# A change to a kernel

A Trainium2 kernel in Tile for eight cores. Each change is traced through the code before it is run; then its result is given, and at the end why.

## The inputs

From the reference program:

~~~python
kernel_name = 'mk_xattn_ffn_d1_seqx_r4_3cdfb0'
~~~

The reference program's inputs, by name, type and shape, before any split over the cores:

~~~text
x: bfloat16 [128, 128, 256]
ctx_1024: bfloat16 [128, 128, 256]
L0_xattn_Wq: bfloat16 [256, 256]
L0_xattn_bq: bfloat16 [256]
L0_xattn_Wk: bfloat16 [256, 256]
L0_xattn_bk: bfloat16 [256]
L0_xattn_Wv: bfloat16 [256, 256]
L0_xattn_bv: bfloat16 [256]
L0_xattn_Wo: bfloat16 [256, 256]
L0_xattn_bo: bfloat16 [256]
L0_ffn_W1: bfloat16 [256, 128]
L0_ffn_b1: bfloat16 [128]
L0_ffn_W2: bfloat16 [128, 8]
L0_ffn_b2: bfloat16 [8]
L0_ffn_expert_W: bfloat16 [8, 256, 256]
L0_ffn_expert_b: bfloat16 [8, 256]
~~~

## The kernel

This version passes the check below.

~~~python
import concourse.tile as tile
import concourse.bass as bass
from concourse import mybir
dt = mybir.dt
F32, F16, BF = dt.float32, dt.float16, dt.bfloat16
A = mybir.AluOpType
AF = mybir.ActivationFunctionType
PSUM = bass.MemoryType.PSUM
DRAM = bass.MemoryType.DRAM
AX = mybir.AxisListType
NG = 8
GS = 2
NT = GS * 128
EPS = 1e-5
def input_shard_spec():
    sh = (("core_a", "core_b", "hbm"), None, None)
    return {"x": sh, "ctx_1024": sh}
def kernel(tc, ins, outs):
    nc = tc.nc
    V, S, P, T = nc.vector, nc.scalar, nc.gpsimd, nc.tensor
    x, ctx, out = ins["x"], ins["ctx_1024"], outs[0]
    W = lambda k: ins[k][:]
    with (
        tc.tile_pool(name="const", bufs=1) as cp,
        tc.tile_pool(name="io", bufs=1) as io,
        tc.tile_pool(name="work", bufs=2) as wk,
        tc.tile_pool(name="ps", bufs=1, space=PSUM) as psp,
        tc.tile_pool(name="dram", bufs=2, space=DRAM) as dp,
    ):
        S.preload_act_table_set("natural_log_exp_and_others")
        BANKS = {"a": 2, "s": 4, "r": 1, "f": 1}
        def ps(shape=(128, 512), d=F32, name="ps", tag="a"):
            return psp.tile(list(shape), d, name=name, tag=tag, bufs=BANKS[tag])
        def xload(eng, src, g, name):
            t = io.tile([128, GS, 256], BF, name=f"{name}{g}")
            eng.dma_start(out=t[:], in_=src[GS * g:GS * g + GS].rearrange("n t d -> t n d"))
            return t
        def wload(eng, key, name):
            t = cp.tile([128, 2, W(key).shape[1]], BF, name=name)
            eng.dma_start(out=t[:], in_=W(key).rearrange("(k p) n -> p k n", p=128))
            return t
        xs, cs = [xload(nc.sync, x, 0, "x")], [xload(nc.scalar, ctx, 0, "c")]
        wk_ = wload(nc.sync, "L0_xattn_Wk", "wk")
        wq = wload(nc.scalar, "L0_xattn_Wq", "wq")
        cols = cp.tile([128, 2, 2], BF, name="cols")
        for i, k in enumerate(("L0_xattn_bq", "L0_xattn_bk")):
            nc.gpsimd.dma_start(out=cols[:, i, :], in_=W(k).rearrange("(h p) -> p h", p=128))
        rows = cp.tile([1, 2, 256], BF, name="rows")
        for i, k in enumerate(("L0_xattn_bv", "L0_xattn_bo")):
            nc.gpsimd.dma_start(out=rows[:, i, :], in_=W(k).rearrange("(o n) -> o n", o=1))
        wv = wload(nc.sync, "L0_xattn_Wv", "wv")
        wo = wload(nc.sync, "L0_xattn_Wo", "wo")
        for g in range(1, 3):
            xs.append(xload(nc.sync, x, g, "x"))
            cs.append(xload(nc.sync, ctx, g, "c"))
        w1 = wload(nc.sync, "L0_ffn_W1", "w1")
        w2 = cp.tile([128, 8], F32, name="w2")
        w2b = cp.tile([128, 8], BF, name="w2b")
        nc.sync.dma_start(out=w2b[:], in_=W("L0_ffn_W2")[:, :])
        b1b = cp.tile([128, 128], BF, name="b1b")
        nc.gpsimd.dma_start(out=b1b[:], in_=W("L0_ffn_b1").partition_broadcast(128))
        b2b = cp.tile([128, 8], BF, name="b2b")
        nc.gpsimd.dma_start(out=b2b[:], in_=W("L0_ffn_b2").partition_broadcast(128))
        eb = cp.tile([16, 256], BF, name="eb")
        V.memset(eb[:], 0.0)
        nc.gpsimd.dma_start(out=eb[0:8], in_=W("L0_ffn_expert_b")[:, :])
        we = cp.tile([128, 2, 8, 256], BF, name="we")
        for k in range(2):
            nc.sync.dma_start(out=we[:, k], in_=W("L0_ffn_expert_W")[:, 128 * k:128 * k + 128, :].rearrange("e p n -> p e n"))
        for g in range(3, NG):
            xs.append(xload(nc.sync, x, g, "x"))
            cs.append(xload(nc.sync, ctx, g, "c"))
        ones = cp.tile([128, 128], F16, name="ones")
        P.memset(ones[:], 1.0)
        idf = cp.tile([128, 128], F16, name="idf")
        P.affine_select(out=idf[:], in_=ones[:], pattern=[[1, 128]], compare_op=A.is_equal, fill=0.0, base=0, channel_multiplier=-1)
        idb = cp.tile([128, 128], BF, name="idb")
        V.tensor_copy(out=idb[:], in_=idf[:])
        rvb = cp.tile([128, 128], BF, name="rvb")
        P.affine_select(out=rvb[:], in_=ones[:], pattern=[[1, 128]], compare_op=A.is_equal, fill=0.0, base=-127, channel_multiplier=1)
        tri = cp.tile([128, 128], F16, name="tri")
        P.affine_select(out=tri[:], in_=ones[:], pattern=[[1, 128]], compare_op=A.is_ge, fill=0.0, base=0, channel_multiplier=-1)
        md0 = cp.tile([128, 64], F16, name="md0")
        P.affine_select(out=md0[0:64], in_=ones[0:64, 0:64], pattern=[[1, 64]], compare_op=A.is_ge, fill=0.0, base=0, channel_multiplier=-1)
        P.affine_select(out=md0[64:128], in_=ones[64:128, 0:64], pattern=[[1, 64]], compare_op=A.is_ge, fill=0.0, base=-63, channel_multiplier=1)
        meo = cp.tile([128, 2], F32, name="meo")
        pidx = cp.tile([128, 1], dt.int32, name="pidx")
        P.iota(pidx[:], pattern=[[0, 1]], base=0, channel_multiplier=1)
        V.tensor_scalar(out=pidx[:], in0=pidx[:], scalar1=16, scalar2=None, op0=A.bitwise_and)
        V.tensor_scalar(out=meo[:, 1:2], in0=pidx[:], scalar1=1.0 / 16, scalar2=None, op0=A.mult)
        V.tensor_scalar(out=meo[:, 0:1], in0=meo[:, 1:2], scalar1=-1.0, scalar2=1.0, op0=A.mult, op1=A.add)
        cen = cp.tile([128, 2, 128], BF, name="cen")
        V.tensor_scalar(out=cen[:, 0, :], in0=idf[:], scalar1=-1.0 / 256, scalar2=None, op0=A.add)
        V.memset(cen[:, 1, :], -1.0 / 256)
        inv256 = cp.tile([128, 2], F16, name="inv256")
        V.memset(inv256[:], 1.0 / 256)
        rev8 = cp.tile([128, 8], F32, name="rev8")
        P.iota(rev8[:], pattern=[[-1, 8]], base=8, channel_multiplier=0, allow_small_or_imprecise_dtypes=True)
        onr = cp.tile([1, NT], BF, name="onr")
        V.memset(onr[:], 1.0)
        epst = cp.tile([128, 1], F32, name="epst")
        V.memset(epst[:], EPS)
        V.tensor_copy(out=w2[:], in_=w2b[:])
        bias = cp.tile([128, 2, 2], F32, name="bias")
        V.tensor_copy(out=bias[:], in_=cols[:])
        bias1 = cp.tile([128, 2, 2], F32, name="bias1")
        V.tensor_scalar(out=bias1[:], in0=bias[:], scalar1=1.0, scalar2=None, op0=A.add)
        vps = []
        for i in range(3):
            vp = cp.tile([128, GS, 8, 64], F16, name=f"vp{i}")
            P.memset(vp[:], 0.0)
            vps.append(vp)
        w1h = cp.tile([128, 2, 128], F16, name="w1h")
        w1l = cp.tile([128, 2, 128], F16, name="w1l")
        wec = cp.tile([128, 2, 8, 256], F16, name="wec")
        def prep_w1():
            pw = ps(name="pw1", tag="f")
            for m in range(2):
                for k in range(2):
                    T.matmul(pw[:, 128 * m:128 * m + 128], lhsT=cen[:, 0 if k == m else 1, :], rhs=w1[:, k, :], start=(k == 0), stop=(k == 1), skip_group_check=True)
            pv = pw[:, 0:256].rearrange("p (k n) -> p k n", k=2)
            yield
            S.activation(w1h[:], pv, AF.Copy)
            V.tensor_tensor(out=w1l[:], in0=pv, in1=w1h[:], op=A.subtract)
        def prep_we():
            for m in range(2):
                for e in range(0, 8, 2):
                    pw = ps(name="pwe", tag="f")
                    for k in range(2):
                        T.matmul(pw[:], lhsT=cen[:, 0 if k == m else 1, :], rhs=we[:, k, e:e + 2, :], start=(k == 0), stop=(k == 1))
                    yield
                    S.activation(wec[:, m, e:e + 2, :], pw[:].rearrange("p (e n) -> p e n", e=2), AF.Copy)
        every = [io.tile([128, 8, GS * 256], BF, name=f"every{g}") for g in range(NG)]
        def store(g):
            ov = out.rearrange("(r g n) t d -> g n t r d", r=8, g=NG)
            ev = every[g][:].rearrange("t r (n d) -> t n r d", n=GS)
            for n in range(GS):
                nc.sync.dma_start(out=ov[g, n], in_=ev[:, n])
        state = [dict() for _ in range(NG)]
        def phase_a(g):
            d = state[g]
            xt, ct = xs[g], cs[g]
            st = wk.tile([128, GS, 6], F32, name="st")
            for n in range(GS):
                V.bn_stats(out=st[:, n, :], in_=xt[:, n, :])
            sm = wk.tile([128, 8, GS], F32, name="sm")
            V.tensor_tensor(out=sm[:, 0], in0=st[:, :, 1], in1=st[:, :, 4], op=A.add)
            V.tensor_tensor(out=sm[:, 1], in0=st[:, :, 1], in1=st[:, :, 4], op=A.subtract)
            V.tensor_tensor(out=sm[:, 2], in0=st[:, :, 2], in1=st[:, :, 5], op=A.add)
            V.tensor_scalar(out=sm[:, 0], in0=sm[:, 0], scalar1=0.5, scalar2=None, op0=A.mult)
            V.tensor_tensor(out=sm[:, 1], in0=sm[:, 1], in1=sm[:, 1], op=A.mult)
            V.scalar_tensor_tensor(out=sm[:, 3], in0=sm[:, 1], scalar=64.0, in1=sm[:, 2], op0=A.mult, op1=A.add)
            S.activation(sm[:, 4], sm[:, 3], AF.Ln, bias=epst[:], scale=1.0 / 256)
            S.activation(sm[:, 5], sm[:, 4], AF.Exp, scale=-0.5)
            xn = wk.tile([128, GS, 256], F16, name="xn")
            for n in range(GS):
                V.tensor_scalar(out=xn[:, n, :], in0=xt[:, n, :], scalar1=sm[:, 0, n:n + 1], scalar2=sm[:, 5, n:n + 1], op0=A.subtract, op1=A.mult)
            yield
            tpc = ps((128, 2, NT), BF, "tpc")
            for n in range(GS):
                for h in range(2):
                    T.transpose(tpc[:, h, 128 * n:128 * n + 128], ct[:, n, 128 * h:128 * h + 128], (rvb if n % 2 else idb)[:])
            cT = wk.tile([128, 2, NT], BF, name="cT")
            S.activation(cT[:], tpc[:], AF.Copy)
            tpx = ps((128, 2, NT), F16, "tpx")
            for n in range(GS):
                for h in range(2):
                    T.transpose(tpx[:, h, 128 * n:128 * n + 128], xn[:, n, 128 * h:128 * h + 128], idf[:])
            xnT = wk.tile([128, 2, NT], F16, name="xnT")
            V.tensor_copy(out=xnT[:], in_=tpx[:])
            qk = wk.tile([128, 4, NT], F16, name="qk")
            for b, src, w in ((1, cT, wk_), (0, xnT, wq)):
                pq = ps((128, 2, NT), F32, name="pq")
                ee = wk.tile([128, 2, NT], F16, name="ee")
                yield
                for h in range(2):
                    for k in range(2):
                        T.matmul(pq[:, h], lhsT=w[:, k, 128 * h:128 * h + 128], rhs=src[:, k, :], start=(k == 0), stop=(k == 1), skip_group_check=True)
                    S.activation(ee[:, h, :], pq[:, h], AF.Exp, bias=bias[:, b, h:h + 1])
                V.tensor_scalar(out=ee[:], in0=ee[:], scalar1=1.0, scalar2=None, op0=A.min)
                for h in range(2):
                    V.scalar_tensor_tensor(out=qk[:, 2 - 2 * b + h, :], in0=pq[:, h], scalar=bias1[:, b, h:h + 1], in1=ee[:, h, :], op0=A.add, op1=A.max)
            d.update(qk=qk)
            yield
            vp = vps[g % 3]
            pv = ps(name="pv")
            for n in range(GS):
                o = pv[:, 256 * n:256 * n + 256]
                for k in range(2):
                    T.matmul(o, lhsT=cT[:, k, 128 * n:128 * n + 128], rhs=wv[:, k, :], start=(k == 0), stop=False, skip_group_check=True)
                T.matmul(o, lhsT=onr[:, 0:128], rhs=rows[:, 0, :], start=False, stop=True, skip_group_check=True)
            pvv = pv[:].rearrange("p (n r e d) -> p n r e d", n=2, e=2, d=16)
            for e in range(2):
                S.activation(vp[:, :, :, 48 * e:48 * e + 16], pvv[:, :, :, e, :], AF.Copy)
            qp = qk[:, 2:4, :]
            qeo = wk.tile([128, 2, 2, NT], F16, name="qeo")
            for e in range(2):
                V.tensor_scalar(out=qeo[:, :, e, :], in0=qp, scalar1=meo[:, e:e + 1], scalar2=None, op0=A.mult)
            yield
            tpq = ps((128, GS, 256), F16, "tpq")
            for n in range(GS):
                for h in range(2):
                    T.transpose(tpq[:, n, 128 * h:128 * h + 128], qk[:, 2 + h, 128 * n:128 * n + 128], idf[:])
            qn = wk.tile([128, GS, 256], F16, name="qn")
            V.tensor_copy(out=qn[:], in_=tpq[:])
            yield
            rz = wk.tile([128, 2, NT], F32, name="rz")
            pz = ps((128, 2, NT), F32, name="pz")
            for h in range(2):
                for n in range(GS):
                    T.matmul(pz[:, h, 128 * n:128 * n + 128], lhsT=qn[:, n, 128 * h:128 * h + 128], rhs=tri[:], start=True, stop=True, skip_group_check=True)
            S.activation(rz[:], pz[:], AF.Ln)
            S.activation(rz[:], rz[:], AF.Exp, scale=-1.0)
            d.update(xt=xt, vp=vp, qk=qk, qeo=qeo, rz=rz)
        def phase_b(g):
            d = state[g]
            xt = d["xt"]
            vp = d["vp"]
            qk = d["qk"]
            qeo = d["qeo"]
            rz = d["rz"]
            sa = wk.tile([128, 4, 2, 2, 2, 64], F16, name="sa")
            sd = wk.tile([128, 4, 2, 2, 64], F16, name="sd")
            pa = [ps(name=f"pa{r}", tag="s") for r in range(4)]
            for n in range(GS):
                for h in range(2):
                    for r in range(4):
                        q0 = 32 * r
                        T.matmul(
                            pa[r][:, 256 * n + 128 * h:256 * n + 128 * h + 128],
                            lhsT=qk[q0:q0 + 32, h, 128 * n:128 * n + 128],
                            rhs=qeo[q0:q0 + 32, h, :, 128 * n + 64:128 * n + 128],
                            start=True, stop=True, tile_position=(q0, 0), skip_group_check=True)
            for r in range(4):
                S.activation(sa[:, r].rearrange("p m h e t -> p (m h e t)"), pa[r][:], AF.Copy)
            for rr in range(0, 4, 2):
                for m in range(2):
                    vv = sa[:, rr:rr + 2, m].rearrange("p r h e t -> p r (h e) t")
                    if m == 0:
                        P.affine_select(out=vv, in_=vv, pattern=[[0, 2], [0, 4], [1, 64]], compare_op=A.is_ge, fill=0.0, base=64, channel_multiplier=-1)
                    else:
                        P.affine_select(out=vv, in_=vv, pattern=[[0, 2], [0, 4], [1, 64]], compare_op=A.is_ge, fill=0.0, base=-63, channel_multiplier=1)
            yield
            pd = [ps(name=f"pd{r}", tag="s") for r in range(4)]
            for n in range(GS):
                bp = 64 * n
                for h in range(2):
                    for r in range(4):
                        q0 = 32 * r
                        T.matmul(
                            pd[r][bp:bp + 64, 128 * h:128 * h + 128],
                            lhsT=qk[q0:q0 + 32, h, 128 * n + bp:128 * n + bp + 64],
                            rhs=qeo[q0:q0 + 32, h, :, 128 * n:128 * n + 64],
                            start=True, stop=True, tile_position=(q0, bp), skip_group_check=True)
            for r in range(4):
                S.activation(sd[:, r].rearrange("p h e t -> p (h e t)"), pd[r][:, 0:256], AF.Copy)
            for n in range(GS):
                v = sd[64 * n:64 * n + 64].rearrange("p r h e t -> p (r h e) t")
                P.affine_select(out=v, in_=v, pattern=[[0, 16], [1, 64]], compare_op=A.is_ge, fill=0.0, base=-63 * n, channel_multiplier=2 * n - 1)
            yield
            oT = wk.tile([128, 2, GS, 128], F16, name="oT")
            av = [ps(name=f"av{i}", tag="s") for i in range(2)]
            for n in range(GS):
                for h in range(2):
                    for e in range(2):
                        for r in range(4):
                            T.matmul(
                                av[n][32 * r:32 * r + 32, 128 * h + 64:128 * h + 128],
                                lhsT=vp[:, n, 4 * h + r, 32 * e:32 * e + 32],
                                rhs=sa[:, r, n, h, e, :],
                                start=(e == 0), stop=(e == 1), tile_position=(0, 32 * r), skip_group_check=True)
            yield
            for h in range(2):
                for e in range(2):
                    for n in range(2):
                        bp = 64 * n
                        for r in range(4):
                            T.matmul(
                                av[n][32 * r:32 * r + 32, 128 * h:128 * h + 64],
                                lhsT=vp[bp:bp + 64, n, 4 * h + r, 32 * e:32 * e + 32],
                                rhs=sd[bp:bp + 64, r, h, e, :],
                                start=(e == 0), stop=(e == 1), tile_position=(bp, 32 * r), skip_group_check=True)
            for n in range(GS):
                zv = rz[:].rearrange("p h (n t) -> p h n t", t=128)[:, :, n, :]
                V.tensor_tensor(out=oT[:, :, n, :], in0=av[n][:, 0:256].rearrange("p (h t) -> p h t", h=2), in1=zv, op=A.mult)
            yield
            x1 = ps((128, 2, NT), F32, name="x1", tag="r")
            for h in range(2):
                for k in range(2):
                    T.matmul(x1[:, h], lhsT=wo[:, k, 128 * h:128 * h + 128], rhs=oT[:, k].rearrange("p n t -> p (n t)"), start=(k == 0), stop=False, skip_group_check=True)
                T.matmul(x1[:, h], lhsT=rows[:, 1, 128 * h:128 * h + 128], rhs=onr[:], start=False, stop=False, skip_group_check=True)
                for n in range(GS):
                    T.matmul(x1[:, h, 128 * n:128 * n + 128], lhsT=xt[:, n, 128 * h:128 * h + 128], rhs=idb[:], start=False, stop=(n == GS - 1), skip_group_check=True)
            x1h = wk.tile([128, 2, NT], F16, name="x1h", bufs=3)
            x1l = wk.tile([128, 2, NT], F16, name="x1l")
            sq = wk.tile([128, 2, NT], BF, name="sq")
            S.activation(x1h[:], x1[:], AF.Copy)
            S.activation(sq[:], x1[:], AF.Square)
            V.tensor_tensor(out=x1l[:], in0=x1[:], in1=x1h[:], op=A.subtract)
            d.update(x1h=x1h, x1l=x1l, sq=sq)
        def phase_r(g):
            d = state[g]
            x1h = d["x1h"]
            x1l = d["x1l"]
            sq = d["sq"]
            pst = ps(name="pst", tag="r")
            for n in range(GS):
                for j, src in enumerate((x1h, sq)):
                    for k in range(2):
                        T.matmul(pst[:, 2 * n + j:2 * n + j + 1], lhsT=src[:, k, 128 * n:128 * n + 128], rhs=inv256[:, 0:1], start=(k == 0), stop=(k == 1), skip_group_check=True)
            s2 = wk.tile([128, 6, GS], F32, name="s2")
            ms = wk.tile([128, GS, 2], F32, name="ms")
            V.tensor_copy(out=ms[:], in_=pst[:, 0:2 * GS].rearrange("p (n j) -> p n j", j=2))
            V.tensor_tensor(out=s2[:, 0], in0=ms[:, :, 0], in1=ms[:, :, 0], op=A.mult)
            V.tensor_tensor(out=s2[:, 1], in0=ms[:, :, 1], in1=s2[:, 0], op=A.subtract)
            V.tensor_scalar(out=s2[:, 1], in0=s2[:, 1], scalar1=0.0, scalar2=None, op0=A.max)
            S.activation(s2[:, 2], s2[:, 1], AF.Ln, bias=epst[:])
            S.activation(s2[:, 3], s2[:, 2], AF.Exp, scale=0.5)
            S.activation(s2[:, 4], s2[:, 2], AF.Exp, scale=-0.5)
            dg = wk.tile([128, GS, 128], F16, name="dg")
            for n in range(GS):
                V.tensor_scalar(out=dg[:, n, :], in0=idf[:], scalar1=s2[:, 3, n:n + 1], scalar2=None, op0=A.mult)
            yield
            pz1 = ps((128, NT), F32, name="pz1", tag="r")
            for i, (w, src) in enumerate(((w1h, x1h), (w1l, x1h), (w1h, x1l))):
                for k in range(2):
                    T.matmul(pz1[:], lhsT=w[:, k, :], rhs=src[:, k, :], start=(i == 0 and k == 0), stop=False, skip_group_check=True)
            T.matmul(pz1[:], lhsT=b1b[:], rhs=dg[:].rearrange("p n t -> p (n t)"), start=False, stop=True, skip_group_check=True)
            hh = wk.tile([128, NT], F32, name="hh")
            S.activation(hh[:], pz1[:], AF.Relu)
            yield
            plg = ps(name="plg", tag="r")
            for n in range(GS):
                T.matmul(plg[:, 8 * n:8 * n + 8], lhsT=hh[:, 128 * n:128 * n + 128], rhs=w2[:], start=True, stop=True, skip_group_check=True)
            lg = wk.tile([128, GS, 8], F32, name="lg")
            wt = wk.tile([128, GS, 8], F32, name="wt")
            mx = wk.tile([128, 2, GS], F32, name="mx")
            go = wk.tile([128, GS, 16], F16, name="go")
            b3 = lambda ap: ap.unsqueeze(2).to_broadcast([128, GS, 8])
            V.tensor_tensor(out=lg[:], in0=b2b[:].unsqueeze(1).to_broadcast([128, GS, 8]), in1=b3(s2[:, 3]), op=A.mult)
            V.tensor_tensor(out=lg[:], in0=plg[:, 0:8 * GS].rearrange("p (n e) -> p n e", e=8), in1=lg[:], op=A.add)
            V.tensor_reduce(out=mx[:, 0], in_=lg[:], axis=AX.X, op=A.max)
            V.tensor_tensor(out=wt[:], in0=lg[:], in1=b3(mx[:, 0]), op=A.is_ge)
            V.tensor_tensor(out=wt[:], in0=wt[:], in1=rev8[:].unsqueeze(1).to_broadcast([128, GS, 8]), op=A.mult)
            V.tensor_reduce(out=mx[:, 1], in_=wt[:], axis=AX.X, op=A.max)
            V.tensor_tensor(out=go[:, :, 0:8], in0=wt[:], in1=b3(mx[:, 1]), op=A.is_equal)
            V.tensor_tensor(out=go[:, :, 8:16], in0=go[:, :, 0:8], in1=b3(s2[:, 4]), op=A.mult)
            yield
            ptg = ps((128, NT), F16, "ptg", tag="r")
            for n in range(GS):
                T.transpose(ptg[0:16, 128 * n:128 * n + 128], go[:, n, :], idf[:])
            gt = wk.tile([16, NT], F16, name="gt")
            S.activation(gt[:], ptg[0:16, :], AF.Copy)
            gd = dp.tile([8, NT], F16, name="gd")
            nc.sync.dma_start(out=gd[:], in_=gt[8:16, :])
            gb = wk.tile([128, 8, NT], F16, name="gb")
            nc.sync.dma_start(out=gb[:], in_=gd[:].rearrange("e t -> (e t)").partition_broadcast(128))
            d.update(gt=gt, gb=gb)
        def phase_f(g):
            d = state[g]
            x1h = d["x1h"]
            gt = d["gt"]
            gb = d["gb"]
            pf = ps((128, GS, 256), F32, name="pf", tag="f")
            for n in range(GS):
                mm = T.matmul(pf[:, n], lhsT=gt[:, 128 * n:128 * n + 128], rhs=eb[:], start=(n == 0), stop=False, skip_group_check=True)
                for h in range(2):
                    T.matmul(pf[:, n, 128 * h:128 * h + 128], lhsT=x1h[:, h, 128 * n:128 * n + 128], rhs=idf[:], start=False, stop=False, skip_group_check=True)
            xes = []
            def mask(e):
                xe = wk.tile([128, 2, 2, NT], F16, name="xe", bufs=6)
                V.tensor_tensor(
                    out=xe[:], in0=x1h[:].unsqueeze(1).to_broadcast([128, 2, 2, NT]),
                    in1=gb[:, e:e + 2].unsqueeze(2).to_broadcast([128, 2, 2, NT]), op=A.mult)
                xes.append(xe)
            mask(0)
            for e in range(8):
                yield
                if e % 2 == 0 and e < 6:
                    mask(e + 2)
                for n in range(GS):
                    for k in range(2):
                        T.matmul(pf[:, n], lhsT=xes[e // 2][:, e % 2, k, 128 * n:128 * n + 128], rhs=wec[:, k, e, :], start=False, stop=(e == 7 and k == 1), skip_group_check=True)
            yield
            ob = wk.tile([128, GS * 256], BF, name="ob")
            S.activation(ob[:], pf[:].rearrange("p n d -> p (n d)"), AF.Copy)
            cc.remote_dma_broadcast_einops(every[g][:], ob[:], remote_sem=cc.sems[g], repeat="R p f -> S p R f")
            cc.wait_inc(cc.sems[g], 16, acquire=[every[g][:]])
            if g > 0:
                store(g - 1)
            if g == NG - 1:
                store(g)
        LAG = {"a": 0, "b": 1, "r": 2, "f": 3}
        ORDER = "r0 f0 f1 a1 b0 f2 r1 a2 f3 b1 r2 a3 f4 b2 f5 r3 a4 f6 b3 a5 f7 f8 b4 f9 a6 a0".split()
        phases = {"a": phase_a, "b": phase_b, "r": phase_r, "f": phase_f}
        def prep():
            yield from prep_w1()
            yield from prep_we()
        with (
            tc.collective(replica_groups=[list(range(8))], shared_outs=[e[:] for e in every], sems=NG) as cc,
            tc.manual_schedule(engines={mybir.EngineType.PE}),
        ):
            prepare = prep()
            run = {}
            run["a", 0] = phase_a(0)
            next(run["a", 0])
            for p in range(NG + 3):
                for piece in ORDER:
                    ph = piece[0]
                    g = p - LAG[ph] + (piece == "a0")
                    if ph == "f" and p in (1, 2):
                        next(prepare, None)
                    if 0 <= g < NG:
                        if (ph, g) not in run:
                            run[ph, g] = phases[ph](g)
                        next(run[ph, g], None)
            assert all(next(gen, None) is None for gen in run.values())
~~~

## The check

Each version is built for the chip and then run in the instruction-level simulator with its race detector on. The run must end, and the outputs must be finite and agree with the reference within bounds. A version can fail by a data race, a semaphore race, a deadlock, NaN or inf, wrong values, a read of memory that it has not written, or a refusal by the build. The simulator fills memory that was never written with NaN and refuses most reads of bytes that still belong to an earlier tile. Tile gives a tile its slot at its first write; tiles of one tag take their slots in the order in which the code first writes them, while other ready work may be reordered; a deadlock over slots is found when the kernel is built. The race detector takes semaphore waits and drains, with what follows from them, as order. Queue order serves between TensorE's matmuls and transposes, except in the row-tile case below; on another engine it does not order a compute instruction's write after an earlier compute instruction's read, whatever the distance. It also counts as data races, when nothing orders them, two engines on one PSUM bank and 32-partition quadrant, reads included; two matmuls from different row tiles of one tiling mode into one bank and quadrant; and two Pool instructions in which different Q7 cores both read or both write the same 16 partitions, the cores being counted from each operand's start partition. A wait on an engine's compute instruction covers its earlier compute instructions. Most reads of SBUF or PSUM bytes last written under another tensor's name are refused, padding included.

## Change 1, to the kernel above

~~~diff
--- before.py
+++ after.py
@@ -180,7 +180,6 @@
                 V.tensor_scalar(out=ee[:], in0=ee[:], scalar1=1.0, scalar2=None, op0=A.min)
                 for h in range(2):
                     V.scalar_tensor_tensor(out=qk[:, 2 - 2 * b + h, :], in0=pq[:, h], scalar=bias1[:, b, h:h + 1], in1=ee[:, h, :], op0=A.add, op1=A.max)
-            d.update(qk=qk)
             yield
             vp = vps[g % 3]
             pv = ps(name="pv")
@@ -197,6 +196,7 @@
             for e in range(2):
                 V.tensor_scalar(out=qeo[:, :, e, :], in0=qp, scalar1=meo[:, e:e + 1], scalar2=None, op0=A.mult)
             yield
+            d.update(xt=xt, vp=vp, qk=qk, qeo=qeo)
             tpq = ps((128, GS, 256), F16, "tpq")
             for n in range(GS):
                 for h in range(2):
@@ -211,14 +211,13 @@
                     T.matmul(pz[:, h, 128 * n:128 * n + 128], lhsT=qn[:, n, 128 * h:128 * h + 128], rhs=tri[:], start=True, stop=True, skip_group_check=True)
             S.activation(rz[:], pz[:], AF.Ln)
             S.activation(rz[:], rz[:], AF.Exp, scale=-1.0)
-            d.update(xt=xt, vp=vp, qk=qk, qeo=qeo, rz=rz)
+            d.update(rz=rz)
         def phase_b(g):
             d = state[g]
             xt = d["xt"]
             vp = d["vp"]
             qk = d["qk"]
             qeo = d["qeo"]
-            rz = d["rz"]
             sa = wk.tile([128, 4, 2, 2, 2, 64], F16, name="sa")
             sd = wk.tile([128, 4, 2, 2, 64], F16, name="sd")
             pa = [ps(name=f"pa{r}", tag="s") for r in range(4)]
@@ -281,7 +280,7 @@
                                 rhs=sd[bp:bp + 64, r, h, e, :],
                                 start=(e == 0), stop=(e == 1), tile_position=(bp, 32 * r), skip_group_check=True)
             for n in range(GS):
-                zv = rz[:].rearrange("p h (n t) -> p h n t", t=128)[:, :, n, :]
+                zv = d["rz"][:].rearrange("p h (n t) -> p h n t", t=128)[:, :, n, :]
                 V.tensor_tensor(out=oT[:, :, n, :], in0=av[n][:, 0:256].rearrange("p (h t) -> p h t", h=2), in1=zv, op=A.mult)
             yield
             x1 = ps((128, 2, NT), F32, name="x1", tag="r")
@@ -390,9 +389,13 @@
                 store(g - 1)
             if g == NG - 1:
                 store(g)
-        LAG = {"a": 0, "b": 1, "r": 2, "f": 3}
-        ORDER = "r0 f0 f1 a1 b0 f2 r1 a2 f3 b1 r2 a3 f4 b2 f5 r3 a4 f6 b3 a5 f7 f8 b4 f9 a6 a0".split()
-        phases = {"a": phase_a, "b": phase_b, "r": phase_r, "f": phase_f}
+        PERIOD = 13.0
+        DUE = (
+            (phase_a, (0.0, 3.0, 5.0, 6.5, 7.5, 9.5, 11.5)),
+            (phase_b, (10.5, 13.5, 16.5, 18.5, 20.5)),
+            (phase_r, (23.5, 27.0, 29.0, 31.5)),
+            (phase_f, (36.5, 37.0, 38.2, 39.4, 40.6, 41.8, 43.0, 44.2, 45.4, 46.6)),
+        )
         def prep():
             yield from prep_w1()
             yield from prep_we()
@@ -400,18 +403,15 @@
             tc.collective(replica_groups=[list(range(8))], shared_outs=[e[:] for e in every], sems=NG) as cc,
             tc.manual_schedule(engines={mybir.EngineType.PE}),
         ):
-            prepare = prep()
-            run = {}
-            run["a", 0] = phase_a(0)
-            next(run["a", 0])
-            for p in range(NG + 3):
-                for piece in ORDER:
-                    ph = piece[0]
-                    g = p - LAG[ph] + (piece == "a0")
-                    if ph == "f" and p in (1, 2):
-                        next(prepare, None)
-                    if 0 <= g < NG:
-                        if (ph, g) not in run:
-                            run[ph, g] = phases[ph](g)
-                        next(run[ph, g], None)
-            assert all(next(gen, None) is None for gen in run.values())
+            todo = [(12.0 + 2.5 * n, 0, 0, None) for n in range(9)]
+            for g in range(NG):
+                for ph, (_, due) in enumerate(DUE):
+                    todo += [(PERIOD * g + t, 1, g, ph) for t in due]
+            run = {(0, None): prep()}
+            for _, _, g, ph in sorted(todo, key=lambda e: e[:3]):
+                if (g, ph) not in run:
+                    run[g, ph] = DUE[ph][0](g)
+                next(run[g, ph], None)
+            for gen in run.values():
+                for _ in gen:
+                    raise AssertionError("a phase has more pieces than due times")
~~~

### Trace

**Step 1. The diff, hunk by hunk.**
- phase_a: the early `d.update(qk=qk)` goes.
- phase_a: `d.update(xt=xt, vp=vp, qk=qk, qeo=qeo)` now stands after the fifth yield, before `tpq`.
- phase_a end and phase_b head: only `rz` is published at the end of phase_a, and phase_b no longer takes it at its start.
- phase_b: `zv` now reads `d["rz"]` at the oT multiply.
- LAG/ORDER/phases are replaced by PERIOD and DUE. This sets the trace order of every piece, hence the turnover of PSUM tags a (2 slots), s (4), r (1), f (1) and of the `work` tags.
- The driver: prep is advanced by `range(9)` entries of todo, a sorted list drives the phases, and a closing loop iterates every generator.

**Step 2. Do the dictionary entries exist when phase_b reads them?**
phase_a pieces for group g are due at 13g + 0, 3, 5, 6.5, 7.5, 9.5, 11.5. The update of xt, vp, qk, qeo runs in the sixth piece, at 13g+9.5. phase_b starts at 13g+10.5 and finds them. `rz` is published at 13g+11.5. Its reader is the fourth piece of phase_b, at 13g+18.5. Both lookups are served, and `rz` is written by the two `S.activation(rz[:]...)` lines before that read.

**Step 3. Do piece counts match due times?**
phase_a yields once after xn, twice in the b loop, then after qk, after qeo and after qn: 6 yields, 7 pieces, 7 times. phase_b: 4 yields, 5 pieces, 5 times. phase_r: 3 yields, 4 pieces, 4 times. phase_f: 8 in the loop and 1 after it, 9 yields, 10 pieces, 10 times. Each generator is exhausted by its last entry, so the closing loop finds nothing in them.

**Step 4. Does prep match its nine entries?**
`prep_w1` yields once. `prep_we` runs 2 × 4 = 8 trips, each with `yield` between the matmuls and `S.activation(wec[:, m, e:e + 2, :], ...)`. That is 9 yields, so 10 resumptions are needed. The entries are at 12.0, 14.5, 17.0, ..., 32.0, nine in all.
- Entry 1 (12.0): pw1 matmuls, stop.
- Entry 2 (14.5): w1h, w1l, then pwe of (m=0, e=0), stop.
- Entry 5 (22.0): activation of (0,4), pwe of (0,6), stop.
- Entry 9 (32.0): activation of (1,4), pwe of (1,6), stop.

The activation that fills `wec[:, 1, 6:8, :]` is still pending. In the old driver, p = 1 and 2 with ten f pieces each gave 20 calls, so it was reached.

**Step 5. When is the pending activation traced?**
It is resumed only by `for gen in run.values(): for _ in gen: raise AssertionError(...)`. `run` starts with the prep generator. Resuming it traces the activation and then the generator ends without another yield, so the assertion does not fire. The activation therefore comes after every phase_f of all eight groups in program order.

**Step 6. What do the phase_f matmuls read?**
Piece e of phase_f has `rhs=wec[:, k, e, :]`. For k=1 and e=6 or 7 these are exactly the bytes not yet written in program order. Group 0 traces them at 44.2 and 45.4, after the last prep entry at 32.0. No earlier line writes that region, so no read-after-write edge can form. Instead the late activation is a write after these reads, and it must wait for all of them, up to group 7. If the program ran, group 0 would read unwritten memory. Whether it gets to run is the next question.

**Step 7. The single slot of tag f.**
`BANKS` gives `"f": 1`. Tiles are first written in the order pw1, eight pwe, pf of group 0, pf of group 1, and so on. The ninth f tile, the pwe of (1,6), is written at 32.0. Its slot is released only after all its accessors, and its one reader is the late activation. The next first write is at 36.5: `mm = T.matmul(pf[:, n], lhsT=gt[...], rhs=eb[:], start=(n == 0), ...)`.
- That pf matmul waits for the pwe slot.
- The slot waits for the activation of `wec[:, 1, 6:8, :]`.
- The activation waits, as a write after a read, for the phase_f matmuls of e=6 and 7.
- Those write pf and come behind the first pf matmul, with PE held to its traced order by `manual_schedule(engines={PE})`.

Could the Scalar instruction simply be hoisted, since only PE is manual? The write-after-read edges on wec forbid it; they lead back to pf. The cycle closes without any freedom in the other engines' order.

**Step 8. The remaining places: other PSUM tags.**
Tag r: x1 of group g is read within its own piece at 13g+20.5, pst at 23.5, pz1 at 27.0, plg at 29.0 and ptg at 31.5, each read in the piece that writes it. x1 of the next group is at 13g+33.5, so one slot turns over. Tag s: pa and pd use four slots each and are drained by their activations in the same piece. av takes two slots at 16.5 and is read at 18.5, with no other s tile between, as the next group's pa is at 23.5. Tag a: each tile is read in the piece of its matmuls or transposes.

**Step 9. SBUF tags and vps.**
x1h has 3 slots: group g is written at 13g+20.5 and last read at 13g+45.4. The fourth x1h is at 13g+59.5, later. gb and gt have 2 slots: the third is at 13g+57.5, after 45.4. qk, qeo and rz have 2 slots: last reads are by 18.5, while the third group writes from 13g+29.5. vp rotates over three buffers, with last read at 18.5 and rewrite at 13g+39+7.5. w1h is needed at 27.0 and is written at 14.5. None of these adds a fault, and no new operand changes engine or memory.

**Step 10. Weighing.**
There are two consequences of one missing prep entry: matmuls that read `wec[:, 1, 6:8, :]` before anything writes it, and a circular wait over the one slot of tag f. The slot cycle holds on every schedule and is met when the kernel is built, before any simulated read could see unwritten bytes. The forecast is a deadlock found by the build; the unwritten read is the runner-up, should the trace refuse it earlier.

Verdict before the run: it deadlocks (chance of passing: 2 in 100).

### Result

The version deadlocked.

~~~text
concourse.bass_interp.DeadlockException: Deadlock detected!
Tile xn_1579 (needed by I-1580, InstTensorScalarPtr from kernel.py::157) is waiting for a slot of tag 'xn' (without tag= or offset=, a tile's tag is its name) of pool 'work' (bufs=2); all of that tag's slots are held by xn_1250, xn_923.
Tile sm_2228 (needed by I-2229, InstTensorTensor from kernel.py::147) is waiting for a slot of tag 'sm' (without tag= or offset=, a tile's tag is its name) of pool 'work' (bufs=2); all of that tag's slots are held by sm_1570, sm_1899.
Tile pf_833 (needed by I-834, InstMatmult from kernel.py::365) is waiting for a slot of tag 'f' of pool 'ps' (bufs=1); all of that tag's slots are held by pwe_785.
If the tiles on a line above must be live at the same time, raise bufs= for their tag or give some of them another tag.
Core 0, ins I-835, InstMatmult from kernel.py::367 deadlocked waiting for instruction I-834, InstMatmult from kernel.py::365 to start in instruction I-835
Core 0, ins I-836, InstMatmult from kernel.py::367 deadlocked waiting for instruction I-835, InstMatmult from kernel.py::367 to start in instruction I-836
Core 0, ins I-836, InstMatmult from kernel.py::367 deadlocked waiting for instruction I-834, InstMatmult from kernel.py::365 to start in instruction I-836
Core 0, ins I-837, InstMatmult from kernel.py::365 deadlocked waiting for instruction I-836, InstMatmult from kernel.py::367 to start in instruction I-837
Core 0, ins I-837, InstMatmult from kernel.py::365 deadlocked waiting for instruction I-835, InstMatmult from kernel.py::367 to start in instruction I-837
Core 0, ins I-837, InstMatmult from kernel.py::365 deadlocked waiting for instruction I-834, InstMatmult from kernel.py::365 to start in instruction I-837
Core 0, ins I-838, InstMatmult from kernel.py::367 deadlocked waiting for instruction I-836, InstMatmult from kernel.py::367 to start in instruction I-838
[cut]
~~~

## Trying a fix

Steps 4, 5 and 7 found this fault: pf_833 waits at line 365 for pwe_785, the eighth pwe, whose activation nine entries never reach. xn and sm queue behind the halted TensorE order. A tenth entry, at 34.5, must trace that activation before pf at 36.5.

~~~diff
--- before.py
+++ after.py
@@ -404,5 +404,5 @@
             tc.manual_schedule(engines={mybir.EngineType.PE}),
         ):
-            todo = [(12.0 + 2.5 * n, 0, 0, None) for n in range(9)]
+            todo = [(12.0 + 2.5 * n, 0, 0, None) for n in range(10)]
             for g in range(NG):
                 for ph, (_, due) in enumerate(DUE):
~~~

Nine yields need ten resumptions, and the tenth falls at 12.0 + 22.5 = 34.5. It writes wec[:, 1, 6:8, :] before the reads at 44.2 and 45.4 and frees the f slot before 36.5. It adds no tile and no TensorE instruction. The remaining risk is a fault hidden behind the deadlock in the new order of pieces, although the slot turnovers recounted for tags a, s, r and f, x1h, gb and vps all close. Chance of passing: 90 in 100.

The patched version passed the check.

The run confirms that the tenth entry ends the deadlock and that no second fault was hidden behind it in the new order; the patched version was not run on a chip. It cures the fault: the activation of the last `pwe` stands before `pf` in program order, and the change keeps all of its due times. The run does not test whether 34.5 is the only time that serves.

## Why change 1 failed

The rule comes from the code and the message: tag `f` has one slot, a tile keeps it until its last reader has run, and a generator with nine yields needs ten resumptions to reach the piece after the last yield. Before the change, twenty `next(prepare, None)` calls, ten each in p = 1 and 2, finished prep, and the calls left over did nothing.

On a chip. The build stops while the instructions are being ordered, so no program exists and nothing reaches a chip.

The trace in hindsight. Steps 4 to 7 decided it, and they hold. Step 9 has wrong numbers that change nothing. "last read at 13g+45.4" for x1h is false: the last `mask(e + 2)` runs at e=4, so the last read is at 13g+41.8, as for `gb`; `gt` is last read at 13g+36.5. "the third group writes from 13g+29.5" is false: `qk` is first written at 13g+26+5.0 = 13g+31.0. The second fault, reading `wec[:, 1, 6:8, :]` before it is written, was never reached; the patched version lacks it, as it writes those bytes at 34.5, before 44.2. Which fault is met first is settled.

To carry over. When a generator's driver changes from repeated calls to a fixed list of due times, count its yields plus one against the entries, and check that the piece after the last yield is traced before the readers of what it writes, and that the release of the slot it reads does not wait for work behind the first write of the tile that needs that slot.
